# A change to a kernel

A Trainium2 kernel in raw Bass. Each change is traced through the code before it is run; then its result is given, and at the end why.

## The inputs

From the reference program:

~~~python
kernel_name = 'mk_macaron_d1_jaxref_r8_b13800'
_drawn_inputs = setup_inputs
def setup_inputs(seed: int=0):
    np.random.seed(seed)
    _w = jnp.asarray
    def _L0_attn_setup():
        import math
        import jax, jax.numpy as jnp
        import numpy as np
        HEADS = 16
        key = jax.random.key(seed)
        k1, k2, k3, k4, k5 = jax.random.split(key, 5)
        B, S, D = (2, 256, 128)
        return {'x': jax.random.normal(k1, (B, S, D), dtype=jnp.float32), 'Wqkv': jax.random.normal(k2, (3 * D, D), dtype=jnp.float32) * (1.0 / math.sqrt(D)), 'bqkv': jax.random.normal(k3, (3 * D,), dtype=jnp.float32) * 0.02, 'Wo': jax.random.normal(k4, (D, D), dtype=jnp.float32) * (1.0 / math.sqrt(D)), 'bo': jax.random.normal(k5, (D,), dtype=jnp.float32) * 0.02}
    _L0_attn_in = _L0_attn_setup()
    def _L0_ffn_setup():
        import jax, jax.numpy as jnp
        import numpy as np
        D_MODEL = 128
        D_MLP = 512
        N_EXPERTS = 8
        TOP_K = 2
        BATCH = 1
        POS = 256
        key = jax.random.key(seed)
        k0, k1, k2, k3, k4 = jax.random.split(key, 5)
        s = 0.02
        x = jax.random.normal(k0, (BATCH, POS, D_MODEL), jnp.float32)
        W_gate = jax.random.normal(k1, (D_MODEL, N_EXPERTS), jnp.float32) * s
        We_gate = jax.random.normal(k2, (N_EXPERTS, D_MODEL, D_MLP), jnp.float32) * s
        We_in = jax.random.normal(k3, (N_EXPERTS, D_MODEL, D_MLP), jnp.float32) * s
        We_out = jax.random.normal(k4, (N_EXPERTS, D_MLP, D_MODEL), jnp.float32) * s
        return {'x': x, 'W_gate': W_gate, 'We_gate': We_gate, 'We_in': We_in, 'We_out': We_out}
    _L0_ffn_in = _L0_ffn_setup()
    _d = {'L0_attn_x': _L0_attn_in['x'], 'L0_attn_Wqkv': _L0_attn_in['Wqkv'], 'L0_attn_bqkv': _L0_attn_in['bqkv'], 'L0_attn_Wo': _L0_attn_in['Wo'], 'L0_attn_bo': _L0_attn_in['bo'], 'L0_ffn_W_gate': _L0_ffn_in['W_gate'], 'L0_ffn_We_gate': _L0_ffn_in['We_gate'], 'L0_ffn_We_in': _L0_ffn_in['We_in'], 'L0_ffn_We_out': _L0_ffn_in['We_out']}
    _x0 = _d['L0_attn_x']
    _d['L0_attn_x'] = jax.random.normal(jax.random.fold_in(jax.random.key(seed), 1), (4, 512, 128), dtype=_x0.dtype)
    del _x0
    return _d
def setup_inputs(seed=0):
    import zlib
    import numpy as np
    out = dict(_drawn_inputs(seed))
    spreads = {}
    factors = {'L0_attn_bqkv': 5.671,
     'L0_attn_bo': 2.837,
     'L0_ffn_W_gate': 8.0,
     'L0_ffn_We_gate': 7.041,
     'L0_ffn_We_in': 7.02,
     'L0_ffn_We_out': 7.017}
    for name, (base, spread) in spreads.items():
        noise = np.random.default_rng([zlib.crc32(name.encode()), seed]).standard_normal(out[name].shape)
        drawn = base * np.exp(spread * noise) if base else spread * noise
        out[name] = jnp.asarray(drawn.astype(out[name].dtype))
    for name, factor in factors.items():
        out[name] = (out[name] * factor).astype(out[name].dtype)
    return out
~~~

## The kernel

This version passes the check below. Parts that the changes do not touch are left out, as marked.

~~~python
import concourse.bass as bass
from concourse import mybir
from contextlib import ExitStack
B, S, D = 4, 512, 128
HEADS, HD = 16, 8
F, E = 512, 8
P = 128
TILES = B * S // P
SLOTS = -(-(2 * TILES + E - 1) // 4) * 4
BLK = S // HEADS
NB = P // BLK
G = D // HD
# ... lines 13 to 17 left out
def tile_no(it, c):
    return c if it is None else it * 4 + c
def half_no(it, c):
    return c // 2 if it is None else it * 2 + c // 2
def quarter_no(it, c):
    return c // 4 if it is None else it + c // 4
def wait(eng, sem, value):
    if isinstance(value, int) and value <= 0:
        return
    eng.wait_ge(sem, value)
def wait_apart(eng, sem, value, ready):
    value = value if isinstance(value, int) else eng.snap(value)
    eng.wait_ge(ready, 1)
    eng.wait_ge(sem, value)
def macaron_kernel(nc, x_in, w_gate_up, w_down, w_att, w_router, b_qk, b_v, b_o, out,
# ... lines 33 to 38 left out
    ds = bass.ds
    ctx = ExitStack()
    with ctx:
        def sb(name, shape, dt=f32):
            return ctx.enter_context(nc.sbuf_tensor(name, shape, dt))
        def ps(name, shape):
            return ctx.enter_context(nc.psum_tensor(name, shape, f32))
        def sem(name):
            return ctx.enter_context(nc.semaphore(name))
        x_sb = sb("x_sb", [P, TILES, D])
# ... lines 49 to 57 left out
        w_o = sb("w_o", [P, 2 * D], f32r)
        w_r = sb("w_r", [P, 2 * E], f32r)
        bqk_sb = sb("bqk_sb", [P, 2])
        bv_sb = sb("bv_sb", [P, NC * HD])
        bo_sb = sb("bo_sb", [P, D])
        ident = sb("ident", [P, P])
        upper = sb("upper", [P, P], bf16)
        ones_b = sb("ones_b", [P, P], bf16)
        rev = sb("rev", [P, E])
# ... lines 67 to 77 stand in the diff
        one2 = sb("one2", [P, TILES, E])
        sel = sb("sel", [P, TILES, E], bf16)
        m1 = sb("m1", [P, TILES])
        m2 = sb("m2", [P, TILES])
        kk = sb("kk", [P, TILES])
        e2 = sb("e2", [P, TILES])
        n_e = sb("n_e", [P, E])
        sl_e = sb("sl_e", [P, E])
        off = sb("off", [P, E])
# ... lines 87 to 112 left out
        xn_all = xn_v[:, :].rearrange("p (n d) -> p n d", n=TILES)
# ... lines 114 to 125 left out
        xr_h, xr_l = ([stack[:, 1024 * (r + 1) + 512 * part:1024 * (r + 1) + 512 * (part + 1)] for r in range(2)]
                      for part in range(2))
# ... lines 128 to 133 left out
        ST0 = ps("ST0", [P, 1024])
        ST1 = ps("ST1", [P, 1024])
        PVB = ps("PVB", [P, 512])
        MISC = ps("MISC", [P, 512])
        SB = [S0, S1]
        ST = [ST0, ST1]
        gate_p = [S0[:, :], S1[:, :]]
        up_p = [ST0[:, 0:512], ST0[:, 512:1024]]
# ... lines 142 to 147 stand in the diff
        a_qz, a_kz, v_ones = [sem(f"a_qz{b}") for b in range(NB)], sem("a_kz"), sem("v_ones")
        const_ready, pool_step = sem("const_ready"), sem("pool_step")
        w_hi_done, w_lo_done = sem("w_hi_done"), sem("w_lo_done")
        small_hi, small_done = sem("small_hi"), sem("small_done")
        dve_step = sem("dve_step")
        class Phase:
            def __init__(self, f):
                self.stats, self.rstd, self.xn, self.xT = (
                    sem(f"stats_{f}"), sem(f"rstd_{f}"), sem(f"xn_{f}"), sem(f"xT_{f}"))
                self.xhi, self.xlo, self.logit, self.lgB = (
                    sem(f"xhi_{f}"), sem(f"xlo_{f}"), sem(f"logit_{f}"), sem(f"lgB_{f}"))
                self.lg, self.gap, self.exp2, self.sel = (
# ... lines 160 to 173 left out
        ffn = [Phase(0), Phase(1)]
        a_stats, a_rstd, a_xn, a_xT, a_xah, a_xal = map(sem, (
            "a_stats", "a_rstd", "a_xn", "a_xT", "a_xah", "a_xal"))
# ... lines 177 to 182 left out
        a_st, a_exp, a_pv, a_o = sem("a_st"), sem("a_exp"), sem("a_pv"), sem("a_o")
        a_ohop, a_nd = sem("a_ohop"), sem("a_nd")
        a_vals, a_vh, a_vl, a_op, a_oB, a_oA, a_x = map(sem, (
            "a_vals", "a_vh", "a_vl", "a_op", "a_oB", "a_oA", "a_x"))
        stored_out = sem("stored_out")
        a_pool_step, a_ob, a_bn, a_rec = map(sem, ("a_pool_step", "a_ob", "a_bn", "a_rec"))
        class Steps:
            def __init__(self, eng, s):
                self.eng, self.s, self.n = eng, s, 0
            def link(self, ins):
                self.n += 1
                ins.then_inc(self.s, 1)
                self.eng.wait_ge(self.s, self.n)
        def sync_program(sp):
            sp.dma_start(x_sb[:, :, :], x_in.rearrange("(n p) d -> p n d", p=P)).then_inc(x_loaded, 16)
# ... lines 198 to 224 left out
            q = ffn[1]
            with sp.Fori(0, TILES // 4) as it:
                sp.wait_ge(q.combined, it * 4 + 4)
                sp.dma_start(out.rearrange("(n p) d -> p n d", p=P)[:, ds(it * 4, 4), :],
                             x_sb[:, ds(it * 4, 4), :]).then_inc(stored_out, 16)
            sp.wait_ge(stored_out, 16 * (TILES // 4))
        def slots_sp(sp, f):
            q = ffn[f]
            def load(it, c):
                j, r = tile_no(it, c), c % 4
                wait(sp, q.xgT, j - 3 if not isinstance(j, int) or j >= 4 else 0)
                sp.dma_start(xg[:, r, :], slot_x[ds(j * P, P), :]).then_inc(q.xg[r], 16)
            def store(it, c):
                j, r = tile_no(it, c), c % 2
                sp.wait_ge(q.y, j + 1)
                sp.dma_start(slot_y[ds(j * P, P), :], y_out[:, r, :]).then_inc(q.stored[r], 16)
# ... lines 241 to 243 left out
            else:
                sp.wait_ge(a_pv, 2 * TILES)
# ... lines 246 to 256 left out
        def attention_sp(sp):
            def qk_write(it, c):
# ... lines 259 to 261 left out
                for k, part, h in ((0, 0, 0), (0, 1, 1), (0, 2, 0), (1, 0, 0), (1, 1, 0), (1, 2, 1)):
                    sp.dma_start(rows[k, P * part:P * (part + 1)],
# ... lines 264 to 275 left out
            def max_write(it, c):
                if it is not None or c > 0:
# ... lines 278 to 288 left out
            def out_hop(it, c):
# ... lines 290 to 294 left out
                src = att_hop.rearrange("(b k d) (g t) -> k (d g) b t", b=NB, k=4, g=G)
                for k in range(2):
                    sp.dma_start(nd[:, k, :].rearrange("p (b t) -> p b t", b=NB), src[k]).then_inc(a_nd, 16)
            def turn(it, c):
                ok = lambda n: it is not None or 0 <= n < TILES
# ... lines 300 to 318 left out
            with eng.Fori(0, 2) as it:
                for c in range(2, 6):
                    turn(it, c)
            for c in range(10, TILES + 2):
                turn(None, c)
        def gpsimd_program(pool):
            st = Steps(pool, pool_step)
            st.link(pool.memset(ident[:, :], 0.0))
# ... lines 327 to 333 stand in the diff
            pool.affine_select(out=upper[:, :], in_=ones_b[:, :], compare_op=ALU.is_gt, fill=0.0,
                               base=0, pattern=[[1, P]], channel_multiplier=-1)
            pool.affine_select(out=before[:, :, :], in_=before[:, :, :], compare_op=ALU.is_gt, fill=0.0,
                               base=0, pattern=[[1, E], [-1, E]], channel_multiplier=0)
            pool.iota(rev[:, :], pattern=[[-1, E]], base=E, channel_multiplier=0,
                      allow_small_or_imprecise_dtypes=True)
            pool.iota(thr[:, :], pattern=[[P, TILES]], base=0, channel_multiplier=0,
                      allow_small_or_imprecise_dtypes=True)
            pool.iota(slot_j[:, :], pattern=[[1, SLOTS]], base=0, channel_multiplier=0,
# ... lines 343 to 349 stand in the diff
                    pool.memset(zeros, 0.0).then_inc(zero_ready, 1)
                    pool.memset(qz[:, :, :].bitcast(f32), 0.0)
                    pool.memset(kz[:, :, :].bitcast(f32), 0.0).then_inc(pads_ready, 1)
                    pool.wait_ge(zeroed, 16 * (SLOTS // 8))
                scatter_pool(pool, f)
                if f == 0:
                    attention_pool(pool, st)
            q = ffn[1]
            for r in range(2):
                pool.wait_ge(q.stored[r], 16 * SLOTS // 2)
            for c in range(2):
                gather(pool, 1, c, 1, c)
            with pool.Fori(1, TILES // 2) as it:
# ... lines 363 to 369 stand in the diff
            link(pool.tensor_tensor(out=r[:, :, 2], in0=r[:, :, 2], in1=r[:, :, 1], op=ALU.mult))
# ... lines 371 to 381 stand in the diff
            for n in range(TILES):
                for k in range(2):
                    pool.indirect_dma_start(slot_x, bass.IndirectOffsetOnAxis(ap=pos[:, n, k:k + 1], axis=0),
                                            xn_all[:, n, :], None).then_inc(q.sent, 16)
        def gather(pool, f, n, turn_no, r):
            q = ffn[f]
            wait(pool, q.combined, n - 1)
# ... lines 389 to 395 stand in the diff
                    .then_inc(q.gathered[r], 16)
        def attention_pool(pool, st):
            q = ffn[0]
            pool.wait_ge(q.sent, 16 * 2 * TILES)
            pool.memset(v_st[:, :, :, :, :], 1.0).then_inc(v_ones, 1)
            for r in range(2):
                pool.wait_ge(q.stored[r], 16 * SLOTS // 2)
            def rest(it, c):
                n = tile_no(it, c)
                pool.wait_ge(a_stats, n + 1)
                steps = [0]
                def link(ins):
# ... lines 408 to 414 stand in the diff
                wait(pool, a_vl, n)
                pool.tensor_tensor(out=vals[:, :], in0=nd[:, 0, :], in1=nd[:, 1, :], op=ALU.mult).then_inc(a_vals, 1)
            def residual(it, c):
                n = tile_no(it, c)
                pool.wait_ge(a_oA, n + 1)
                xt = x_sb[:, ds(n, 1), :].rearrange("p a d -> p (a d)")
                pool.tensor_tensor(out=oA[:, :], in0=oA[:, :], in1=bo_sb[:, :], op=ALU.add).then_inc(a_ob, 1)
                pool.wait_ge(a_ob, n + 1)
# ... lines 423 to 428 stand in the diff
                    rest(it, c + 4)
                if ok(c - 2):
                    residual(it, c - 2)
                if ok(c + 5):
                    gather(pool, 0, tile_no(it, c + 5), half_no(it, c + 5) + 1, (c + 5) % 2)
            gather(pool, 0, 0, 1, 0)
            for_turns(pool, turn)
        def scalar_program(act):
            act.wait_ge(small_loaded, 64)
            act.activation(w_qk[:, :, 0, :], w_small[:, 0:2 * D].rearrange("p (k d) -> p k d", k=2), ACT.Copy).then_inc(small_hi, 1)
# ... lines 439 to 444 stand in the diff
                        for r in range(4):
                            act.wait_ge(w_raw[r], it * 32 + 32)
                            we = w_exp[:, ds(it * 4 + r, 1), :].rearrange("p a c -> p (a c)")
                            act.activation(we[:, 0:2048].rearrange("p (k h f) -> p k h f", k=2, h=2)[:, :, 0, :],
                                           stage[:, r, 0:1024].rearrange("p (k f) -> p k f", k=2), ACT.Copy)
                            act.activation(we[:, 2048:3072].rearrange("p (c h d) -> p c h d", c=4, h=2)[:, :, 0, :],
                                           stage[:, r, 1024:1536].rearrange("p (c d) -> p c d", c=4), ACT.Copy).then_inc(w_hi_done, 1)
# ... lines 452 to 466 stand in the diff
            q = ffn[f]
            def turn(it, c):
                ok = lambda n: it is not None or 0 <= n < SLOTS
                j = tile_no(it, c)
                if ok(c + 1):
                    act.wait_ge(q.xgT, j + 2)
                    wait(act, q.up, j)
                    act.activation(xg_h[:, (c + 1) % 2, :], xg_p, ACT.Copy).then_inc(q.xgh, 1)
# ... lines 475 to 478 left out
                if ok(c - 1):
                    act.wait_ge(q.hT, j)
                    wait(act, q.outp, j - 2)
                    act.activation(hT_h[:, (c - 1) % 2, :], hT_p[(c - 1) % 2], ACT.Copy).then_inc(q.hTh, 1)
                if ok(c - 2):
                    act.wait_ge(q.outp, j - 1)
                    wait(act, q.y, j - 2)
                    act.activation(yB[:, :], y_p[:, D:2 * D], ACT.Copy).then_inc(q.yB, 1)
# ... lines 487 to 495 left out
        def attention_act(act):
            def exps(it, c, k):
                n, cp, b = tile_no(it, c), k // NB, k % NB
                act.wait_ge(a_st, n * 8 + k + 1)
                wait(act, a_pv, n * 2 + cp - 1)
                act.activation(prob[:, cp, b, :, :].rearrange("p c s -> p (c s)"), ST[k % 2][:, :], ACT.Exp,
                               scale=HD ** -0.5).then_inc(a_exp, 1)
            def fill_kz(it, c, b):
# ... lines 504 to 507 left out
                act.activation(kz[rows, b, :], k_st(r)[rows, :].bitcast(f32), ACT.Copy).then_inc(a_kz, 1)
            def negm(it, c):
# ... lines 510 to 512 left out
                act.activation(neg_m[:, :], MISC[0:NB * NC, 0:P], ACT.Copy, scale=-1.0).then_inc(a_negm, 1)
            def xa_evac(it, c):
# ... lines 515 to 517 left out
                act.activation(xa_f[:, :], MISC[:, 0:P], ACT.Copy)
                act.activation(xa[:, 0, :], MISC[:, 0:P], ACT.Copy).then_inc(a_xah, 1)
            def qk_evac(it, c):
# ... lines 521 to 523 left out
                for k in range(2):
                    ins = act.activation(qk_hl[:, k, 0, :], MISC[:, P * (k + 1):P * (k + 2)], ACT.Identity,
                                         bias=bqk_sb[:, k:k + 1])
                ins.then_inc(a_qkh, 1)
            def o_evac(it, c):
                n = tile_no(it, c)
                act.wait_ge(a_pv, n * 2 + 2)
                wait(act, a_ohop, n * 16)
                act.activation(o_sb[:, :], PVB[:, :], ACT.Copy).then_inc(a_o, 1)
            def vals_hi(it, c):
                n = tile_no(it, c)
                act.wait_ge(a_vals, n + 1)
                wait(act, a_op, n)
                act.activation(vh[:, 0, :], vals[:, :], ACT.Copy).then_inc(a_vh, 1)
            def op_evac(it, c):
                n = tile_no(it, c)
                act.wait_ge(a_op, n + 1)
                wait(act, a_oA, n)
# ... lines 542 to 547 stand in the diff
                    if k == 6 and ok(c + 4):
                        xa_evac(it, c + 4)
                    if k == 7 and ok(c + 4):
                        qk_evac(it, c + 4)
                    if ok(c):
                        exps(it, c, k)
                    if k < 2 and ok(c):
                        fill_kz(it, c, k + 2)
                    if 4 <= k < 6 and ok(c + 1):
                        fill_kz(it, c + 1, k - 4)
                    if k == 1 and ok(c - 2):
                        vals_hi(it, c - 2)
                    if k == 2 and ok(c - 1):
                        o_evac(it, c - 1)
                    if k == 3 and ok(c - 2):
                        op_evac(it, c - 2)
            for_turns(act, turn)
# ... lines 565 to 571 stand in the diff
                    dve.tensor_tensor(w_qk[:, :, 1, :], w_small[:, 0:2 * D].rearrange("p (k d) -> p k d", k=2),
                                      w_qk[:, :, 0, :].bitcast(f32), ALU.subtract)
                    dve.tensor_tensor(w_o[:, D:2 * D], w_small[:, 2 * D:3 * D], w_o[:, 0:D].bitcast(f32), ALU.subtract)
                    dve.tensor_tensor(w_r[:, E:2 * E], w_small[:, 4 * D:4 * D + E], w_r[:, 0:E].bitcast(f32),
                                      ALU.subtract).then_inc(small_done, 1)
                route_dve(dve, st, f)
                if f == 0:
                    with dve.Fori(0, E // 4) as it:
                        for r in range(4):
                            dve.wait_ge(w_hi_done, it * 4 + r + 1)
                            we = w_exp[:, ds(it * 4 + r, 1), :].rearrange("p a c -> p (a c)")
                            gu = we[:, 0:2048].rearrange("p (k h f) -> p k h f", k=2, h=2)
                            dn = we[:, 2048:3072].rearrange("p (c h d) -> p c h d", c=4, h=2)
                            dve.tensor_tensor(gu[:, :, 1, :], stage[:, r, 0:1024].rearrange("p (k f) -> p k f", k=2),
                                              gu[:, :, 0, :].bitcast(f32), ALU.subtract)
                            dve.tensor_tensor(dn[:, :, 1, :], stage[:, r, 1024:1536].rearrange("p (c d) -> p c d", c=4),
# ... lines 588 to 594 stand in the diff
                    for k in range(2):
                        combine(dve, 1, it * 2 + c, it + 1, c, k)
        def combine(dve, f, n, turn_no, r, k):
            q = ffn[f]
            if k == 0:
                dve.wait_ge(q.gathered[r], turn_no * 32)
            else:
                dve.wait_ge(q.half, n + 1)
            xt = x_sb[:, ds(n, 1), :].rearrange("p a d -> p (a d)")
# ... lines 604 to 638 stand in the diff
            rev_b = rev[:, :].unsqueeze(1).to_broadcast(te)
            def first_of_max(logits, m, one):
                link(dve.tensor_reduce(m[:, :], logits, X, ALU.max))
                link(dve.tensor_tensor(r1[:, :, :], logits, wide(m[:, :]), ALU.is_equal))
                link(dve.tensor_tensor(r1[:, :, :], r1[:, :, :], rev_b, ALU.mult))
                link(dve.tensor_reduce(kk[:, :], r1[:, :, :], X, ALU.max))
                link(dve.tensor_tensor(one[:, :, :], r1[:, :, :], wide(kk[:, :]), ALU.is_equal))
            first_of_max(lg[:, :, :], m1, one1)
            link(dve.scalar_tensor_tensor(out=r2[:, :, :], in0=one1[:, :, :], scalar=-3e38, in1=lg[:, :, :],
                                          op0=ALU.mult, op1=ALU.add))
            first_of_max(r2[:, :, :], m2, one2)
            dve.tensor_tensor(e2[:, :], m2[:, :], m1[:, :], ALU.subtract).then_inc(q.gap, 1)
            dve.tensor_tensor(sel[:, :, :], one1[:, :, :], one2[:, :, :], ALU.add).then_inc(q.sel, 1)
            dve.wait_ge(q.exp2, 1)
            link(dve.tensor_scalar(out=kk[:, :], in0=e2[:, :], scalar1=1.0, scalar2=2.0, op0=ALU.add, op1=ALU.mult))
            link(dve.reciprocal(wts[:, :, 0], kk[:, :]))
            link(dve.tensor_tensor(wts[:, :, 1], wts[:, :, 0], e2[:, :], ALU.mult))
            dve.wait_ge(q.rank, 1)
            link(dve.tensor_copy(n_e[:, :], MISC[:, 128:128 + E]))
            link(dve.tensor_tensor(cmp[:, :, :], thr[:, :].unsqueeze(1).to_broadcast([P, E, TILES]),
                                   n_e[:, :].unsqueeze(2).to_broadcast([P, E, TILES]), ALU.is_lt))
            link(dve.tensor_reduce(sl_e[:, :], cmp[:, :, :], X, ALU.add))
            link(dve.tensor_tensor(mm[:, :, :], before[:, :, :], sl_e[:, :].unsqueeze(1).to_broadcast([P, E, E]), ALU.mult))
            link(dve.tensor_reduce(off[:, :], mm[:, :, :], X, ALU.add))
            dve.tensor_tensor(incl[:, :], off[:, :], sl_e[:, :], ALU.add)
            link(dve.tensor_scalar(out=offs[:, :], in0=off[:, :], scalar1=float(P), scalar2=None, op0=ALU.mult))
            link(dve.tensor_tensor(r1[:, :, :], MISC[:, 0:P].rearrange("p (n e) -> p n e", e=E),
                                   offs[:, :].unsqueeze(1).to_broadcast(te), ALU.add))
            dve.tensor_tensor(r2[:, :, :], r1[:, :, :], one1[:, :, :], ALU.mult)
            link(dve.tensor_tensor(r1[:, :, :], r1[:, :, :], one2[:, :, :], ALU.mult))
            dve.tensor_reduce(posf[:, :, 0], r2[:, :, :], X, ALU.add)
            link(dve.tensor_reduce(posf[:, :, 1], r1[:, :, :], X, ALU.add))
            dve.tensor_copy(pos[:, :, :], posf[:, :, :]).then_inc(q.pos, 1)
            link(dve.tensor_tensor(se[:, :, :], incl[0:1, :].unsqueeze(1).to_broadcast([1, SLOTS, E]),
                                   slot_j[:, :].unsqueeze(2).to_broadcast([1, SLOTS, E]), ALU.is_le))
            link(dve.tensor_reduce(sef[:, :], se[:, :, :], X, ALU.add))
            link(dve.tensor_scalar(out=sef[:, :], in0=sef[:, :], scalar1=float(E - 1), scalar2=float(WE),
                                   op0=ALU.min, op1=ALU.mult))
            dve.tensor_copy(slot_w[:, :], sef[:, :]).then_inc(q.slotw, 1)
        def slots_dve(dve, f):
            q = ffn[f]
            def turn(it, c):
                ok = lambda n: it is not None or 0 <= n < SLOTS
                j = tile_no(it, c)
                if ok(c + 1):
                    dve.wait_ge(q.xgh, j + 2)
                    dve.tensor_tensor(xg_l[:, (c + 1) % 2, :], xg_p, xg_h[:, (c + 1) % 2, :].bitcast(f32),
                                      ALU.subtract).then_inc(q.xgl, 1)
                if ok(c):
                    dve.wait_ge(q.silu, j + 1)
                    dve.wait_ge(q.up, j + 1)
                    wait(dve, q.hT, j - 1)
                    dve.tensor_tensor(h_act[:, c % 2, :], up_p[c % 2], s_act[:, c % 2, :], ALU.mult).then_inc(q.h, 1)
                if ok(c - 1):
                    dve.wait_ge(q.hTh, j)
                    dve.tensor_tensor(hT_l[:, (c - 1) % 2, :], hT_p[(c - 1) % 2], hT_h[:, (c - 1) % 2, :].bitcast(f32),
                                      ALU.subtract).then_inc(q.hTl, 1)
                if ok(c - 2):
                    dve.wait_ge(q.yB, j - 1)
# ... lines 698 to 718 stand in the diff
                dve.wait_ge(a_xah, n + 1)
                dve.tensor_tensor(xa[:, 1, :], xa_f[:, :], xa[:, 0, :].bitcast(f32), ALU.subtract).then_inc(a_xal, 1)
            def qk_lo(it, c):
                n = tile_no(it, c)
                dve.wait_ge(a_qkh, n + 1)
                for k in range(2):
                    ins = dve.scalar_tensor_tensor(out=qk_hl[:, k, 1, :], in0=MISC[:, P * (k + 1):P * (k + 2)],
                                                   scalar=bqk_sb[:, k:k + 1], in1=qk_hl[:, k, 0, :].bitcast(f32),
                                                   op0=ALU.add, op1=ALU.subtract)
                ins.then_inc(a_qkl, 1)
            def v_add(it, c):
                n = tile_no(it, c)
                dve.wait_ge(a_vp, n + 1)
                if it is None and n == 0:
                    dve.wait_ge(v_ones, 1)
                wait(dve, a_pv, n * 2 - 6 if not isinstance(n, int) or n >= 4 else 0)
                dve.tensor_tensor(v_st[:, c % 4, :, :, 0:HD],
                                  MISC[:, 3 * P:4 * P].rearrange("p (b c d) -> p b c d", b=NB, c=NC),
                                  bv_sb[:, :].rearrange("p (c d) -> p c d", c=NC).unsqueeze(1).to_broadcast([P, NB, NC, HD]),
                                  ALU.add).then_inc(a_v, 1)
            def row_max(it, c, u):
                n = tile_no(it, c)
                dve.wait_ge(a_s, n * 16 + u + 1)
                dve.tensor_reduce(mx[:, c % 2, u:u + 1], SB[u % 2][:, :], X, ALU.max).then_inc(a_max, 1)
# ... lines 743 to 746 left out
            def vals_lo(it, c):
                n = tile_no(it, c)
                dve.wait_ge(a_vh, n + 1)
                dve.tensor_tensor(vh[:, 1, :], vals[:, :], vh[:, 0, :].bitcast(f32), ALU.subtract).then_inc(a_vl, 1)
            def project(it, c):
                n = tile_no(it, c)
                dve.wait_ge(a_oB, n + 1)
                wait(dve, a_x, n)
# ... lines 755 to 760 stand in the diff
                    if u == 0 and ok(c - 2):
                        reciprocals(it, c - 2)
                    if ok(c + 4):
                        if u in (2, 3):
                            combined(it, c + 4, u - 2)
                        if u == 4:
                            stats(it, c + 4)
                        if u == 5:
# ... lines 769 to 775 left out
                    if ok(c + 4):
                        if u == 9:
                            xn(it, c + 4)
                        if u == 12:
                            xa_lo(it, c + 4)
                        if u == 15:
                            qk_lo(it, c + 4)
            for_turns(dve, turn)
        def tensor_program(pe):
            pe.wait_ge(const_ready, 1)
            for f in range(2):
                route_pe(pe, f)
# ... lines 788 to 812 stand in the diff
            for s in range(1, TILES):
                pe.matmul(MISC[:, E * s:P], ones_b[:, :], flat[:, 0:P - E * s], start=False, stop=(s == TILES - 1))
            for n in range(TILES):
                ins = pe.matmul(MISC[:, P:P + E], ones_b[:, :], flat[:, E * n:E * n + E], start=(n == 0), stop=(n == TILES - 1))
            ins.then_inc(q.rank, 1)
        def slots_pe(pe, f):
            q = ffn[f]
            pe.wait_ge(q.slotw, 1)
# ... lines 821 to 823 left out
            def turn(it, c):
                ok = lambda n: it is not None or 0 <= n < SLOTS
                j = tile_no(it, c)
                if c % 4 == 0:
                    lo, hi = (c - 4, c + 4) if it is not None else (max(c - 4, 0), min(c + 4, SLOTS))
                    _, vals_ = nc.values_load_multi_w_load_instructions(
                        slot_w[0:1, ds(tile_no(it, lo), hi - lo)], engines=[mybir.EngineType.PE], min_val=0, max_val=WE * (E - 1),
                        skip_runtime_bounds_check_because="slot_w is min(., E - 1) * WE")
# ... lines 832 to 838 left out
                if ok(c):
                    xh, xl = xg_h[:, c % 2, :], xg_l[:, c % 2, :]
                    for dst, free, done, base in ((gate_p[c % 2], q.silu, q.gate, 0), (up_p[c % 2], q.h, q.up, 1024)):
                        wait(pe, free, j - 1)
                        pe.matmul(dst, xh, flat[:, ds(w_up + base, F)], start=True, stop=False)
                        pe.matmul(dst, xh, flat[:, ds(w_up + (base + F), F)], start=False, stop=False)
                        pe.matmul(dst, xl, flat[:, ds(w_up + base, F)], start=False, stop=True).then_inc(done, 1)
                if ok(c - 1):
# ... lines 847 to 849 left out
                    for k in range(4):
                        ins = pe.transpose(hT_p[r][:, P * k:P * (k + 1)], h_act[:, r, P * k:P * (k + 1)], ident[:, :])
                    ins.then_inc(q.hT, 1)
                if ok(c - 2):
# ... lines 854 to 856 left out
                    for k in range(4):
                        for part, src in enumerate((hT_h, hT_l)):
                            ins = pe.matmul(y_p, src[:, r, P * k:P * (k + 1)], flat[:, ds(w_down + (2048 + 256 * k), 2 * D)],
                                            start=(k == 0 and part == 0), stop=(k == 3 and part == 1))
                    ins.then_inc(q.outp, 1)
            slot_turns(pe, turn)
        def attention_pe(pe):
            def cols(t, b, c=None):
                t = t[:, b, :]
                return t if c is None else t[:, P * c:P * (c + 1)]
            def scores_for_max(it, c, u):
# ... lines 868 to 874 left out
                pe.matmul(SB[u % 2][:, :], qz[:, b, P * ch:P * (ch + 1)], k_st(r), start=True, stop=True).then_inc(a_s, 1)
            def scores(it, c, k):
# ... lines 877 to 883 left out
                for cc in range(2):
                    ch = 2 * cp + cc
                    ins = pe.matmul(ST[k % 2][:, 512 * cc:512 * (cc + 1)], kz[:, b, P * ch:P * (ch + 1)], q_st(r),
                                    start=True, stop=True)
                ins.then_inc(a_st, 1)
            def values(it, c, cp, cc):
# ... lines 890 to 896 left out
                for b in range(NB):
                    ins = pe.matmul(PVB[32 * b:32 * b + 32, :], v_st[:, c % 4, b, 2 * cp + cc, :], prob[:, cp, b, cc, :],
                                    start=(cp == 0 and cc == 0), stop=(cp == 1 and cc == 1))
                if cc == 1:
                    ins.then_inc(a_pv, 1)
            def max_t(it, c):
                n = tile_no(it, c)
                pe.wait_ge(a_max, n * 16 + 16)
                if it is not None or n + 2 < TILES:
# ... lines 906 to 908 left out
                pe.transpose(MISC[0:NB * NC, 0:P], mx[:, c % 2, :], ident[:, :]).then_inc(a_mT, 1)
            def x_t(it, c):
# ... lines 911 to 913 left out
                pe.transpose(MISC[:, 0:P], xn_t[:, c % 2, :], ident[:, :]).then_inc(a_xT, 1)
            def qk(it, c):
                n = tile_no(it, c)
                pe.wait_ge(a_xal, n + 1)
                for k in range(2):
                    o = MISC[:, P * (k + 1):P * (k + 2)]
                    pe.matmul(o, w_qk[:, k, 0, :], xa[:, 0, :], start=True, stop=False)
                    pe.matmul(o, w_qk[:, k, 0, :], xa[:, 1, :], start=False, stop=False)
                    ins = pe.matmul(o, w_qk[:, k, 1, :], xa[:, 0, :], start=False, stop=True)
                ins.then_inc(a_qk, 1)
            def v(it, c):
                n = tile_no(it, c)
                if it is not None or n >= 2:
# ... lines 927 to 930 left out
                for b in range(NB):
                    for g in range(GC):
                        ins = pe.matmul(MISC[32 * g:32 * g + 32, 3 * P + 32 * b:3 * P + 32 * b + 32],
                                        xa_f[:, BLK * b:BLK * (b + 1)], wv[:, g, :], start=True, stop=True)
                ins.then_inc(a_vp, 1)
            def project(it, c):
                n = tile_no(it, c)
                pe.wait_ge(a_vl, n + 1)
                pe.wait_ge(a_o, n + 2 if it is not None or n + 1 < TILES else TILES)
                pe.matmul(PVB[:, 0:2 * P], vh[:, 0, :], w_o[:, :], start=True, stop=False)
# ... lines 941 to 946 stand in the diff
                    if ok(c):
                        scores(it, c, k)
                    if ok(c + 2):
                        scores_for_max(it, c + 2, 2 * k)
                        scores_for_max(it, c + 2, 2 * k + 1)
                    if k == 0 and ok(c + 1):
                        max_t(it, c + 1)
                    if k < 2 and ok(c - 1):
# ... lines 955 to 971 left out
def kernel(**inputs):
# ... lines 973 to 994 left out
    aps = {k: nc.dram_tensor(k, v.shape, f32, kind="ExternalInput").ap() for k, v in arrays.items()}
# ... lines 996 to 1003 left out
~~~

## The check

Each version is built for the chip and then run in the instruction-level simulator with its race detector on. The run must end, and the outputs must be finite and agree with the reference within bounds. A version can fail by a data race, a semaphore race, a deadlock, NaN or inf, wrong values, a read of memory that it has not written, or a refusal by the build. The simulator fills memory that was never written with NaN and refuses most reads of bytes that still belong to an earlier tile.

## Change 1, to the kernel above

~~~diff
--- before.py
+++ after.py
@@ -67,11 +67,11 @@
         thr = sb("thr", [P, TILES])
         slot_j = sb("slot_j", [1, SLOTS])
         before = sb("before", [P, E, E])
-        halves = sb("halves", [P, 12])
+        halves = sb("halves", [P, 3, TILES])
         carrier = sb("carrier", [P, 1])
-        st6 = sb("st6", [P, TILES, 6])
-        mv = sb("mv", [P, TILES, 2])
-        rs = sb("rs", [P, TILES, 4])
+        st6 = sb("st6", [P, TILES + 1, 6])
+        mv = sb("mv", [P, TILES + 1, 2])
+        rs = sb("rs", [P, TILES + 1, 4])
         lgB = sb("lgB", [P, TILES, E])
         lg = sb("lg", [P, TILES, E])
         one1 = sb("one1", [P, TILES, E])
@@ -142,6 +142,7 @@
         hT_p = [ST1[:, 0:512], ST1[:, 512:1024]]
         xg_p = PVB[:, 0:P]
         y_p = MISC[:, 0:2 * D]
+        logit_p = MISC[:, 256:512].rearrange("p (k h e) -> p k h e", k=TILES, h=2)
         x_loaded, small_loaded, w_raw = sem("x_loaded"), sem("small_loaded"), [sem(f"w_raw{i}") for i in range(4)]
         zero_ready, zeroed, hop_init = sem("zero_ready"), sem("zeroed"), sem("hop_init")
         stack_ready, pads_ready = sem("stack_ready"), sem("pads_ready")
@@ -327,7 +328,7 @@
             pool.memset(ones_b[:, :], 1.0)
             st.link(pool.memset(before[:, :, :], 1.0))
             for k, value in enumerate((-0.5, 1.5, EPS)):
-                ins = pool.memset(halves[:, 4 * k:4 * k + 4], value)
+                ins = pool.memset(halves[:, k, :], value)
             st.link(ins)
             pool.affine_select(out=ident[:, :], in_=ident[:, :], compare_op=ALU.not_equal, fill=1.0,
                                base=0, pattern=[[-1, P]], channel_multiplier=1)
@@ -343,7 +344,9 @@
                       allow_small_or_imprecise_dtypes=True).then_inc(const_ready, 1)
             pool.wait_ge(const_ready, 1)
             for f in range(2):
-                route_pool(pool, st, f)
+                if f == 0:
+                    rstd_pool(pool, st, f, 0)
+                rstd_pool(pool, st, f, 1)
                 if f == 0:
                     pool.memset(stack[:, 0:S].bitcast(f32), 0.0)
                     pool.memset(stack[:, S:2 * S].bitcast(f32), 1.0).then_inc(stack_ready, 1)
@@ -363,7 +366,7 @@
                 for c in range(2):
                     gather(pool, 1, it * 2 + c, it + 1, c)
         def rstd_chain(pool, link, m, r):
-            c = [halves[:, k * 4:k * 4 + m.shape[1]] for k in range(3)]
+            c = [halves[:, k, 0:m.shape[1]] for k in range(3)]
             link(pool.tensor_tensor(out=r[:, :, 1], in0=m[:, :, 1], in1=c[2], op=ALU.add))
             link(pool.tensor_tensor(out=r[:, :, 0], in0=r[:, :, 1], in1=c[0], op=ALU.pow))
             link(pool.tensor_tensor(out=r[:, :, 2], in0=r[:, :, 0], in1=r[:, :, 0], op=ALU.mult))
@@ -371,11 +374,13 @@
             link(pool.tensor_tensor(out=r[:, :, 2], in0=r[:, :, 2], in1=c[0], op=ALU.mult))
             link(pool.tensor_tensor(out=r[:, :, 2], in0=r[:, :, 2], in1=c[1], op=ALU.add))
             return pool.tensor_tensor(out=r[:, :, 3], in0=r[:, :, 2], in1=r[:, :, 0], op=ALU.mult)
-        def route_pool(pool, st, f):
-            q = ffn[f]
-            for i in range(TILES // 4):
-                pool.wait_ge(q.stats, i + 1)
-                rstd_chain(pool, st.link, mv[:, 4 * i:4 * i + 4, :], rs[:, 4 * i:4 * i + 4, :]).then_inc(q.rstd, 1)
+        GROUPS = TILES // 4
+        BATCHES = ((0, GROUPS - 1), (GROUPS - 1, GROUPS))
+        def rstd_pool(pool, st, f, batch):
+            q = ffn[f]
+            first, last = BATCHES[batch]
+            pool.wait_ge(q.stats, last)
+            rstd_chain(pool, st.link, mv[:, 4 * first:4 * last, :], rs[:, 4 * first:4 * last, :]).then_inc(q.rstd, 1)
         def scatter_pool(pool, f):
             q = ffn[f]
             pool.wait_ge(q.pos, 1)
@@ -389,7 +394,7 @@
             pool.tensor_copy(out=pos_now[:, r, :], in_=pos[:, ds(n, 1), :].rearrange("p a k -> p (a k)"))\
                 .then_inc(q.pos_now, 1)
             pool.wait_ge(q.pos_now, n + 1)
-            pool.tensor_tensor(out=carrier[:, :], in0=halves[:, 0:1], in1=halves[:, 0:1], op=ALU.add)
+            pool.tensor_tensor(out=carrier[:, :], in0=halves[:, 0, 0:1], in1=halves[:, 0, 0:1], op=ALU.add)
             for k in range(2):
                 pool.indirect_dma_start(yg[:, r, k, :], None, slot_y,
                                         bass.IndirectOffsetOnAxis(ap=pos_now[:, r, k:k + 1], axis=0))\
@@ -408,7 +413,7 @@
                     steps[0] += 1
                     ins.then_inc(a_pool_step, 1)
                     pool.wait_ge(a_pool_step, n * 6 + steps[0])
-                rstd_chain(pool, link, mv[:, 0:1, :], rs[:, 0:1, :]).then_inc(a_rstd, 1)
+                rstd_chain(pool, link, mv[:, TILES:TILES + 1, :], rs[:, TILES:TILES + 1, :]).then_inc(a_rstd, 1)
             def normalise(it, c):
                 n = tile_no(it, c)
                 pool.wait_ge(a_rec, n + 1)
@@ -423,6 +428,8 @@
                 pool.tensor_tensor(out=xt, in0=xt, in1=oA[:, :], op=ALU.add).then_inc(a_x, 1)
             def turn(it, c):
                 ok = lambda n: it is not None or 0 <= n < TILES
+                if it is None and c == TILES + 1:
+                    rstd_pool(pool, st, 1, 0)
                 if ok(c - 2):
                     normalise(it, c - 2)
                 if ok(c + 4):
@@ -439,6 +446,9 @@
             act.activation(w_o[:, 0:D], w_small[:, 2 * D:3 * D], ACT.Copy).then_inc(small_hi, 1)
             act.activation(w_r[:, 0:E], w_small[:, 4 * D:4 * D + E], ACT.Copy).then_inc(small_hi, 1)
             for f in range(2):
+                if f == 0:
+                    split_act(act, f, 0)
+                split_act(act, f, 1)
                 route_act(act, f)
                 if f == 0:
                     with act.Fori(0, E // 4) as it:
@@ -452,15 +462,16 @@
                 slots_act(act, f)
                 if f == 0:
                     attention_act(act)
-        def route_act(act, f):
-            q = ffn[f]
-            for i in range(TILES // 4):
+        def split_act(act, f, batch):
+            q = ffn[f]
+            for i in range(*BATCHES[batch]):
                 act.wait_ge(q.xT, i + 1)
                 wait(act, q.logit, i - 1)
                 act.activation(xr_h[i % 2], SB[i % 2][:, :], ACT.Copy).then_inc(q.xhi, 1)
-            act.wait_ge(q.logit, TILES // 4)
-            act.activation(lgB[:, :, :], PVB[:, 0:256].rearrange("p (k h e) -> p k h e", k=TILES, h=2)[:, :, 1, :],
-                           ACT.Copy).then_inc(q.lgB, 1)
+        def route_act(act, f):
+            q = ffn[f]
+            act.wait_ge(q.logit, GROUPS)
+            act.activation(lgB[:, :, :], logit_p[:, :, 1, :], ACT.Copy).then_inc(q.lgB, 1)
             act.wait_ge(q.gap, 1)
             act.activation(e2[:, :], e2[:, :], ACT.Exp).then_inc(q.exp2, 1)
         def slots_act(act, f):
@@ -542,6 +553,8 @@
                 act.activation(oB[:, :], PVB[:, P:2 * P], ACT.Copy).then_inc(a_oB, 1)
             def turn(it, c):
                 ok = lambda n: it is not None or 0 <= n < TILES
+                if it is None and c == TILES + 1:
+                    split_act(act, 1, 0)
                 for k in range(8):
                     if k == 1 and ok(c + 1):
                         negm(it, c + 1)
@@ -565,7 +578,15 @@
         def vector_program(dve):
             st = Steps(dve, dve_step)
             for f in range(2):
-                norm_dve(dve, st, f)
+                if f == 0:
+                    dve.wait_ge(x_loaded, 16)
+                    for i in range(GROUPS):
+                        stats_dve(dve, st, i).then_inc(ffn[0].stats, 1)
+                    norm_dve(dve, 0, 0)
+                else:
+                    dve.wait_ge(a_x, TILES)
+                    stats_dve(dve, st, GROUPS - 1).then_inc(ffn[1].stats, 1)
+                norm_dve(dve, f, 1)
                 if f == 0:
                     dve.wait_ge(const_ready, 1)
                     dve.wait_ge(small_hi, 3)
@@ -588,7 +609,7 @@
                                               dn[:, :, 0, :].bitcast(f32), ALU.subtract).then_inc(w_lo_done, 1)
                 slots_dve(dve, f)
                 if f == 0:
-                    attention_dve(dve)
+                    attention_dve(dve, st)
             q = ffn[1]
             with dve.Fori(0, TILES // 2) as it:
                 for c in range(2):
@@ -604,35 +625,33 @@
             w = wts[:, ds(n, 1), :].rearrange("p a k -> p (a k)")
             dve.scalar_tensor_tensor(out=xt, in0=yg[:, r, k, :], scalar=w[:, k:k + 1], in1=xt, op0=ALU.mult, op1=ALU.add)\
                 .then_inc(q.combined if k else q.half, 1)
-        def norm_dve(dve, st, f):
-            q = ffn[f]
-            if f == 0:
-                dve.wait_ge(x_loaded, 16)
-            else:
-                dve.wait_ge(a_x, TILES)
-            for i in range(TILES // 4):
-                for k in range(4):
-                    ins = dve.bn_stats(st6[:, 4 * i + k, :], x_sb[:, 4 * i + k, :])
-                st.link(ins)
-                for k in range(4):
-                    ins = dve.bn_aggr(mv[:, 4 * i + k, :], st6[:, 4 * i + k, :])
-                ins.then_inc(q.stats, 1)
-            for i in range(TILES // 4):
-                dve.wait_ge(q.rstd, i + 1)
-                for k in range(4):
-                    n = 4 * i + k
-                    ins = dve.tensor_scalar(out=xn_all[:, n, :], in0=x_sb[:, n, :], scalar1=mv[:, n, 0:1],
-                                            scalar2=rs[:, n, 3:4], op0=ALU.subtract, op1=ALU.mult)
-                ins.then_inc(q.xn, 1)
+        def stats_dve(dve, st, i):
+            for k in range(4):
+                ins = dve.bn_stats(st6[:, 4 * i + k, :], x_sb[:, 4 * i + k, :])
+            st.link(ins)
+            for k in range(4):
+                ins = dve.bn_aggr(mv[:, 4 * i + k, :], st6[:, 4 * i + k, :])
+            return ins
+        def norm_dve(dve, f, batch):
+            q = ffn[f]
+            first, last = BATCHES[batch]
+            dve.wait_ge(q.rstd, batch + 1)
+            for i in range(first, last + 1):
+                if i < last:
+                    for k in range(4):
+                        n = 4 * i + k
+                        ins = dve.tensor_scalar(out=xn_all[:, n, :], in0=x_sb[:, n, :], scalar1=mv[:, n, 0:1],
+                                                scalar2=rs[:, n, 3:4], op0=ALU.subtract, op1=ALU.mult)
+                    ins.then_inc(q.xn, 1)
+                if i > first:
+                    r = (i - 1) % 2
+                    dve.wait_ge(q.xhi, i)
+                    dve.tensor_tensor(xr_l[r], SB[r][:, :], xr_h[r].bitcast(f32), ALU.subtract).then_inc(q.xlo, 1)
         def route_dve(dve, st, f):
             q = ffn[f]
             link = st.link
-            for i in range(TILES // 4):
-                dve.wait_ge(q.xhi, i + 1)
-                dve.tensor_tensor(xr_l[i % 2], SB[i % 2][:, :], xr_h[i % 2].bitcast(f32), ALU.subtract).then_inc(q.xlo, 1)
             dve.wait_ge(q.lgB, 1)
-            dve.tensor_tensor(lg[:, :, :], PVB[:, 0:256].rearrange("p (k h e) -> p k h e", k=TILES, h=2)[:, :, 0, :],
-                              lgB[:, :, :], ALU.add).then_inc(q.lg, 1)
+            dve.tensor_tensor(lg[:, :, :], logit_p[:, :, 0, :], lgB[:, :, :], ALU.add).then_inc(q.lg, 1)
             dve.wait_ge(q.lg, 1)
             te = [P, TILES, E]
             wide = lambda a: a.unsqueeze(2).to_broadcast(te)
@@ -698,21 +717,21 @@
                     wait(dve, q.stored[c % 2], half_no(it, c - 2) * 16)
                     dve.tensor_tensor(y_out[:, c % 2, :], y_p[:, 0:D], yB[:, :], ALU.add).then_inc(q.y, 1)
             slot_turns(dve, turn)
-        def attention_dve(dve):
+        def attention_dve(dve, st):
             def combined(it, c, k):
                 combine(dve, 0, tile_no(it, c), half_no(it, c) + 1, c % 2, k)
             def stats(it, c):
                 n = tile_no(it, c)
                 wait_apart(dve, ffn[0].combined, n + 1, const_ready)
-                dve.bn_stats(st6[:, 0, :], x_sb[:, ds(n, 1), :].rearrange("p a d -> p (a d)")).then_inc(a_bn, 1)
+                dve.bn_stats(st6[:, TILES, :], x_sb[:, ds(n, 1), :].rearrange("p a d -> p (a d)")).then_inc(a_bn, 1)
             def moments(it, c):
                 wait_apart(dve, a_bn, tile_no(it, c) + 1, const_ready)
-                dve.bn_aggr(mv[:, 0, :], st6[:, 0, :]).then_inc(a_stats, 1)
+                dve.bn_aggr(mv[:, TILES, :], st6[:, TILES, :]).then_inc(a_stats, 1)
             def xn(it, c):
                 n = tile_no(it, c)
                 dve.wait_ge(a_rstd, n + 1)
                 dve.tensor_scalar(out=xn_t[:, c % 2, :], in0=x_sb[:, ds(n, 1), :].rearrange("p a d -> p (a d)"),
-                                  scalar1=mv[:, 0, 0:1], scalar2=rs[:, 0, 3:4], op0=ALU.subtract, op1=ALU.mult)\
+                                  scalar1=mv[:, TILES, 0:1], scalar2=rs[:, TILES, 3:4], op0=ALU.subtract, op1=ALU.mult)\
                     .then_inc(a_xn, 1)
             def xa_lo(it, c):
                 n = tile_no(it, c)
@@ -755,6 +774,12 @@
                 dve.tensor_tensor(oA[:, :], PVB[:, 0:P], oB[:, :], ALU.add).then_inc(a_oA, 1)
             def turn(it, c):
                 ok = lambda n: it is not None or 0 <= n < TILES
+                if it is None and 12 <= c < 15:
+                    dve.wait_ge(a_x, 4 * (c - 11))
+                    stats_dve(dve, st, c - 12).then_inc(ffn[1].stats, 1)
+                if it is None and c == TILES + 1:
+                    dve.wait_ge(a_pv, 2 * TILES)
+                    norm_dve(dve, 1, 0)
                 for u in range(16):
                     if ok(c + 2):
                         row_max(it, c + 2, u)
@@ -788,25 +813,31 @@
                 slots_pe(pe, f)
                 if f == 0:
                     attention_pe(pe)
-        def route_pe(pe, f):
-            q = ffn[f]
-            for i in range(TILES // 4 + 1):
-                if i < TILES // 4:
+        def logits_pe(pe, f, batch):
+            q = ffn[f]
+            first, last = BATCHES[batch]
+            for i in range(first, last + 1):
+                if i < last:
                     pe.wait_ge(q.xn, i + 1)
                     wait(pe, q.xlo, i - 1)
                     for k in range(4):
                         ins = pe.transpose(SB[i % 2][:, P * k:P * (k + 1)], xn_all[:, 4 * i + k, :], ident[:, :])
                     ins.then_inc(q.xT, 1)
-                if i > 0:
+                if i > first:
                     pe.wait_ge(q.xlo, i)
                     if i == 1 and f == 0:
                         pe.wait_ge(small_done, 1)
                     for k in range(4):
                         n = 4 * (i - 1) + k
                         for part, src in enumerate((xr_h, xr_l)):
-                            ins = pe.matmul(PVB[:, 16 * n:16 * n + 16], src[(i - 1) % 2][:, P * k:P * (k + 1)], w_r[:, :],
-                                            start=(part == 0), stop=(part == 1))
+                            ins = pe.matmul(MISC[:, 256 + 16 * n:256 + 16 * n + 16], src[(i - 1) % 2][:, P * k:P * (k + 1)],
+                                            w_r[:, :], start=(part == 0), stop=(part == 1))
                     ins.then_inc(q.logit, 1)
+        def route_pe(pe, f):
+            q = ffn[f]
+            if f == 0:
+                logits_pe(pe, f, 0)
+            logits_pe(pe, f, 1)
             pe.wait_ge(q.sel, 1)
             flat = sel[:, :, :].rearrange("p n e -> p (n e)")
             pe.matmul(MISC[:, 0:P], upper[:, :], flat, start=True, stop=False)
@@ -941,6 +972,8 @@
                 pe.matmul(PVB[:, 0:2 * P], vh[:, 1, :], w_o[:, :], start=False, stop=True).then_inc(a_op, 1)
             def turn(it, c):
                 ok = lambda n: it is not None or 0 <= n < TILES
+                if it is None and c == TILES + 1:
+                    logits_pe(pe, 1, 0)
                 for k in range(8):
                     if k == 7 and ok(c + 4):
                         qk(it, c + 4)
~~~

### Trace

**Step 1. The hunks.**
- Allocations: `halves` becomes [P, 3, 16]; `st6`, `mv`, `rs` gain row 16.
- `logit_p` = `MISC[:, 256:512]`.
- The Pool memsets fill `halves[:, k, :]`.
- `route_pool` becomes `rstd_pool` with `BATCHES = ((0,3),(3,4))`, on `q.stats` and `q.rstd`.
- `carrier` reads `halves[:, 0, 0:1]`; attention's `rstd_chain` uses row 16.
- Turn 17 of Pool gains `rstd_pool(pool, st, 1, 0)`.
- ACT: `split_act` is split from `route_act`; `lgB` reads `logit_p`; turn 17 gains `split_act(act, 1, 0)`.
- DVE: `stats_dve` and `norm_dve(f, batch)`, which now holds the `xr_l` subtract; `lg` reads `logit_p`; attention statistics use row 16; turns 12 to 14 gain stats, turn 17 gains `norm_dve(dve, 1, 0)`.
- PE: `logits_pe` writes `MISC[:, 256+16n:...]` in place of `PVB`; turn 17 gains `logits_pe(pe, 1, 0)`.

**Step 2. Constants and shapes.** TILES = 16, GROUPS = 4, NB = 4. `halves[:, k, 0:12]` fits 16 columns, and the memsets cover all of it before `st.link(ins)`. Row 16 of `st6`, `mv`, `rs` is written by `bn_stats`, `bn_aggr` and `rstd_chain` before each read. SBUF growth is about 200 bytes per partition. Logit columns end at 256 + 16·15 + 16 = 512, the end of `MISC`. The Pool operands are SBUF only.

**Step 3. Counts for f = 0.** `stats` reaches 4. Pool waits for 3, then 4, and `rstd` reaches 1, then 2, matching `batch + 1`.
- DVE batch 0: `xn` goes 1, 2, 3, and `xlo` goes 1, 2, 3 after `xhi` 1, 2, 3.
- PE batch 0: transposes 0, 1, 2, and logits after `xlo` 1, 2, 3.
- ACT i = 2 needs `xT` ≥ 3 and `logit` ≥ 1. PE issues logits 0 at i = 1, before transposes 2.

No cycle lies among these three semaphores. Batch 1, i = 3: PE waits `xn` ≥ 4 and `xlo` ≥ 2 and writes `SB[1]`, whose readers finished at `xlo` = 2. ACT waits `logit` ≥ 2 before rewriting `xr_h[1]`.

**Step 4. The `small_done` wait.** Logits 0 sit behind `if i == 1 and f == 0: pe.wait_ge(small_done, 1)`. Who raises it, and when? DVE does, in the `if f == 0:` block that follows `norm_dve(dve, f, 1)`. Before the change the `xlo` subtracts were in `route_dve`, after that block. They now sit in `norm_dve`, ahead of it. Run by hand:
- DVE i = 0: normalises group 0, `xn` = 1.
- PE i = 0: transposes 0, `xT` = 1. ACT i = 0: `xhi` = 1.
- DVE i = 1: `xn` = 2, waits `xhi` ≥ 1, `xlo` = 1.
- PE i = 1: transposes 1, `xT` = 2; `xlo` ≥ 1 passes; it stops at `small_done` ≥ 1.
- ACT i = 1: `xT` ≥ 2 is met, the `logit` wait of 0 is skipped, `xhi` = 2.
- DVE i = 2: `xn` = 3, `xhi` ≥ 2 is met, `xlo` = 2.
- DVE i = 3: `dve.wait_ge(q.xhi, i)` needs 3.
- ACT i = 2: `act.wait_ge(q.xT, 3)`. The third increment of `xT` comes from PE's i = 2.

PE is still at i = 1, behind `small_done`. This corrects step 3's scope: the cycle runs through a semaphore that step 3 left out.

**Step 5. Is there another source of `small_done`?** The printed increment is `dve.tensor_tensor(w_r[:, E:2 * E], ...).then_inc(small_done, 1)`. The diff's context fixes the order in `vector_program`: `norm_dve(dve, 0, 0)`, then `norm_dve(dve, f, 1)`, then `if f == 0: dve.wait_ge(const_ready, 1)`, `dve.wait_ge(small_hi, 3)`, then the three subtracts at the same indentation. ACT raises `small_hi`, not `small_done`. No hunk adds an increment or moves the block. The Trainium skill (PSUM, Partial Sum Buffer) states that VectorE's queue is strict FIFO, so the subtract cannot pass the `xhi` ≥ 3 wait ahead of it. The ring is closed: DVE waits on ACT (`xhi` 3), ACT on PE (`xT` 3), PE on DVE (`small_done` 1). It does not depend on timing.

**Step 6. Can a race come before the stop?** Only the work up to step 4 runs.
- `stats_dve`: `st.link` orders `bn_stats` before `bn_aggr`.
- Pool reads `mv[:, 0:12]` after `stats` ≥ 3 while DVE writes rows 12 to 15, disjoint bytes in SBUF.
- `S0`: PE writes, ACT reads after `xT` ≥ 1, DVE after `xhi` ≥ 1. `S1` follows one count later, in another bank.
- The wait `xhi` ≥ 2 is met by ACT's in-order increments alone, and `rstd` ≥ 1 by Pool's first increment. A later second increment comes from the same engine.
- `xr_h` and `xr_l` are views of `stack` at columns 1024 and above. Pool's memsets of `stack[:, 0:S]` and `[S:2S]` cover 0 to 1023, so they are disjoint.
- `xn_all` views `xn_v`, and `zeros` is defined in lines left out; the timing of these writes at f = 0 is close to the earlier one, and the printed lines do not decide an overlap.
- No matmul into `MISC` is issued before the stop.

The printed lines show no race ahead of the ring.

**Step 7. The rest, briefly.** These places are never reached.
- Logit groups in `MISC` open with `start=True` one after another; each group closes before the next clears the bits, and data stays. The rank matmul into `MISC[:, 0:P]` waits `q.sel`, which follows both reads of `logit_p`.
- DVE turn 12 waits `a_x` ≥ 4, turn 14 `a_x` ≥ 12. At the head of turn 14, residuals come from Pool's turns up to 13, tile 11, so `a_x` = 12 can be reached.
- Turn 17: DVE waits `a_pv` ≥ 32 and `rstd` ≥ 1 before `project` of tile 15; Pool's wait for `stats` ≥ 3 was met at turn 14. For f = 1 no `small_done` wait exists, so this ring does not recur.
- PE's turn-17 writes to `MISC` and `SB` against the last attention readers depend on lines left out, as does the aliasing of `xn_v` with `v_st`.

**Step 8. Weighing.** The ring of steps 4 and 5 forms on every schedule, in the first routing phase, before any logit is written. Possible races at turn 17 come far later. The operands and sizes give no ground for a refusal by the build. The forecast is a deadlock: PE held at `pe.wait_ge(small_done, 1)`, ACT at `xT` ≥ 3, DVE at `xhi` ≥ 3.

Verdict before the run: it deadlocks (chance of passing: 2 in 100).

### Result

The version deadlocked.

~~~text
DeadlockException: Deadlock detected!
simulate(): machine quiescent with 27 timeline(s) still parked — deadlock:
  core 0 I-1713: parked on SemWait { wait: SyncWait { sync_type: semaphore, id: 127, ant_name: Some("xT_0"), wait_mode: sem_ge_imm, wait_value: Some(3), wait_reg: None }, receive_overhead_ns: 4 }
  core 0 I-3035: parked on SemWait { wait: SyncWait { sync_type: semaphore, id: 128, ant_name: Some("xhi_0"), wait_mode: sem_ge_imm, wait_value: Some(3), wait_reg: None }, receive_overhead_ns: 7 }
  core 0 I-4744: parked on SemWait { wait: SyncWait { sync_type: semaphore, id: 122, ant_name: Some("small_done"), wait_mode: sem_ge_imm, wait_value: Some(1), wait_reg: None }, receive_overhead_ns: 29 }
[cut]
~~~

## Trying a fix

Steps 4 and 5 found this ring: the message's `xT_0` at 3 is ACT's wait, `xhi_0` at 3 is DVE's, and `small_done` at 1 is PE's. The other parked timelines are cut. `small_done` must precede DVE's first `xhi` wait; f = 1 has no such wait.

~~~diff
--- before.py
+++ after.py
@@ -583,9 +583,7 @@
                     for i in range(GROUPS):
                         stats_dve(dve, st, i).then_inc(ffn[0].stats, 1)
-                    norm_dve(dve, 0, 0)
                 else:
                     dve.wait_ge(a_x, TILES)
                     stats_dve(dve, st, GROUPS - 1).then_inc(ffn[1].stats, 1)
-                norm_dve(dve, f, 1)
                 if f == 0:
                     dve.wait_ge(const_ready, 1)
@@ -596,4 +594,6 @@
                     dve.tensor_tensor(w_r[:, E:2 * E], w_small[:, 4 * D:4 * D + E], w_r[:, 0:E].bitcast(f32),
                                       ALU.subtract).then_inc(small_done, 1)
+                    norm_dve(dve, 0, 0)
+                norm_dve(dve, f, 1)
                 route_dve(dve, st, f)
                 if f == 0:
~~~

DVE now raises `small_done` before both `norm_dve` batches. Its inputs, `const_ready` and `small_hi` = 3, come from Pool and ACT ahead of any routing wait, so no new ring forms. All counts and allocations stay. The remaining risk is turn 17, never reached so far: `xn_all` probably shares bytes with `v_st`, guarded by `a_pv` ≥ 32, and `MISC` and `SB` are reused after attention through left-out waits. The printed order favours a pass. Chance of passing: 86 in 100.

The patched version passed the check.

The run confirms that `small_done` ahead of `norm_dve(dve, 0, 0)` cures the deadlock; on a chip it was not run. The normalisation of all 16 tiles at f = 0 gives up its freedom to run before `small_hi` reaches 3. "`small_done` must precede DVE's first `xhi` wait" is too strong: it need only precede the wait for 3. "f = 1 has no such wait" holds only for PE's `small_done` wait: DVE waits for `xhi` at f = 1 too. The forecast's sharing of `xn_all` with `v_st` guesses at left-out lines, which the pass does not prove.

## Why change 1 failed

The rule comes from the code: an engine passes no `wait_ge` of its own program until the count is met, so an increment placed behind that wait cannot feed it. Before the change, `norm_dve` for f = 0 waited only on `x_loaded`, its own step semaphore and `q.rstd`; the `xhi` waits stood in `route_dve`, behind the increment. The waits are in the program itself, so a chip would hang too (not run).

The trace in hindsight. Steps 4 and 5 decided it and hold: the hand run stopped at the three waits that the simulator then printed. Step 3 had left `small_done` out of its counts and is false there: for batch 0 `xT`, `xhi` and `xlo` stop at 2, not 3, and no logits are issued. Step 6's doubt over `xn_v` and `zeros` rested on left-out lines; the failing run ended in a deadlock, not a race. Step 7's doubts over PE's turn-17 writes to `MISC` and `SB`, and over `xn_v` against `v_st`, rested on such lines too. The patched version keeps that turn-17 code unchanged, and the simulator's check accepts it; on a chip it is not run.

To carry over. When a cross-engine wait is moved earlier in one engine's program, list every increment it now precedes and follow each to its waiter, including one-time waits such as `if i == 1 and f == 0`. Run the loop by hand up to the trip where the counts stop.
